# A change to a kernel

A Trainium2 kernel in raw Bass. Each change is traced through the code before it is run; then its result is given, and at the end why.

## The inputs

The reference program's inputs, by name, type and shape:

~~~text
L0_attn_a_x: float32 [8, 256, 128]
L0_attn_a_Mq: float32 [128, 512]
L0_attn_a_Mk: float32 [128, 512]
L0_attn_a_Mv: float32 [128, 128]
L0_attn_b_wq: float32 [128, 128]
L0_attn_b_w_down: float32 [128, 64]
L0_attn_b_wk_up: float32 [64, 128]
L0_attn_b_wv_up: float32 [64, 128]
L0_attn_b_wo: float32 [128, 128]
L0_ffn_w_gate: float32 [128, 8]
L0_ffn_b_gate: float32 [8]
L0_ffn_W1: float32 [8, 128, 512]
L0_ffn_b1: float32 [8, 512]
L0_ffn_W2: float32 [8, 512, 128]
L0_ffn_b2: float32 [8, 128]
~~~

## The kernel

This version passes the check below. Parts that the changes do not touch are left out, as marked.

~~~python
from contextlib import ExitStack
import numpy as np
import concourse.bass as bass
from concourse import mybir
ALU = mybir.AluOpType
ACT = mybir.ActivationFunctionType
AX = mybir.AxisListType
F32 = mybir.dt.float32
BF16 = mybir.dt.bfloat16
I32 = mybir.dt.int32
U32 = mybir.dt.uint32
P = 128
D = 128
B = 8
T = 256
NT = B * T // P
EPS = 1e-5
HA = 8
KA = 64
VA = D // HA
RT = T // HA
# ... lines 22 to 48 left out
def build(nc, x_in, Mq_in, Mk_in, Mv_in, wq_in, wdown_in, wkup_in, wvup_in, wo_in,
          wg_in, bg_in, W1_in, b1_in, W2_in, b2_in, cst_in, sel_in, out, xs_dram):
    with ExitStack() as ctx:
        def sb(name, shape, dt=F32):
            return ctx.enter_context(nc.sbuf_tensor(name, shape, dt))
        def sem(name):
            return ctx.enter_context(nc.semaphore(name))
        x = sb("x", [P, NT, D])
        xnb = sb("xnb", [P, 2, 2, D])
        xnT = sb("xnT", [D, NT + 2, P])
        xnTb = sb("xnTb", [D, 2, 2, P])
        cst = sb("cst", [P, NCST])
        def const(name):
            a, b = CST[name]
            return cst[:, a:b]
        ident = const("ident")
        stat = sb("stat", [P, 2, 2, 6])
        mv = sb("mv", [P, 2, 2, 2])
        rstd = sb("rstd", [P, 2, 2])
        consts = sb("consts", [P, 2, 2])
        Mq = sb("Mq", [D, HA * KA])
        Mk = sb("Mk", [D, HA * KA])
        Mv = sb("Mv", [D, HA * VA])
        xb = sb("xb", [D, 2, T])
        QT = sb("QT", [P, 2, HA, P])
        keys = sb("keys", [P, 2 * 2 * 4 * HA * RT])
        KH = keys[:, 0:2 * 4 * HA * RT].rearrange("p (a s j i) -> p a s j i", a=2, s=4, i=RT)
        Va = sb("Va", [P, 2, 2, HA * VA])
        E = sb("E", [P, 4, 2, 2, T])
        nmax = sb("nmax", [P, 4, 4])
# ... lines 79 to 85 stand in the diff
        b2 = sb("b2", [P, NE, D])
        wg = sb("wg", [D, NE])
        bg = sb("bg", [P, NE])
        zeros = sb("zeros", [P, D])
        lg = sb("lg", [P, 2, NE])
        lmax = sb("lmax", [P, 2])
        lsub = sb("lsub", [P, NT, NE])
        lexp = sb("lexp", [P, NT, NE])
        route_p = sb("route_p", [P, 2, NT])
        cand = sb("cand", [P, 2, NE])
        cmax = sb("cmax", [P, 2])
        onehot = sb("onehot", [P, 2, NE])
        pair = sb("pair", [P, NE])
        sofar = sb("sofar", [P, NE])
        above = sb("above", [P, NE, NT])
        tiles = sb("tiles", [P, 4, NE])
        place = sb("place", [P, 2, NE])
        mine = sb("mine", [P, 2, NE])
        pos_f = sb("pos_f", [P, 2])
        pos = sb("pos", [P, NT], U32)
        posb = sb("posb", [P, 2, 2], U32)
        past = sb("past", [P, SLOTS, NE])
        expert_f = sb("expert_f", [P, SLOTS])
# ... lines 109 to 114 left out
        xgT = sb("xgT", [D, 2, P])
        hb = sb("hb", [P, 2, MLP])
        hT = sb("hT", [P, 2, MC, P])
        yo = sb("yo", [P, 2, D])
        yg = sb("yg", [P, NT, D])
        sel = sb("sel", [P, HB, P], BF16)
        identb = sb("identb", [P, P], BF16)
        wq = sb("wq", [D, HB * DB])
        wdown = sb("wdown", [D, LAT])
        wkv = sb("wkv", [LAT, 2 * D])
        wo = sb("wo", [D, D])
        latT = sb("latT", [LAT, T])
        turn = sb("turn", [P, 2, 2, 2, D])
        rest = sb("rest", [P, 2, 2, D])
        rest2 = sb("rest2", [P, 2, 2, D])
        qs = sb("qs", [P, 2, 2, HB, 64], BF16)
        ks = sb("ks", [P, 2, 2, HB, 64], BF16)
        vst = sb("vst", [P, 2, 2, D])
        Vb = sb("Vb", [P, 2, 2, HB, 32])
        nm = sb("nm", [P, 2, HB])
        nmr = sb("nmr", [P, 2, HB])
        ms = sb("ms", [P, 2, P], BF16)
        mT = sb("mT", [P, 2, P], BF16)
# ... lines 138 to 144 stand in the diff
        kT = keys[:, :].bitcast(BF16).rearrange("p (a n h t) -> p a n h t", a=2, h=2, t=T)
        Eb = E[:, :, :, :, :].rearrange("p s h c q -> p (s h c q)")[:, 0:2 * 3 * 512].rearrange(
            "p (a k c) -> p a k c", a=2, c=512)
        pb = [ctx.enter_context(nc.psum_tensor(f"bank{i}", [P, 512], F32)) for i in range(4)]
        S4 = ctx.enter_context(nc.psum_tensor("S4", [P, 4, 512], F32))
        S = [S4[:, 0:2, :], S4[:, 2:4, :]]
        loaded = sem("loaded")
        x_loaded = [sem(f"x_loaded{g}") for g in range(4)]
        stored = sem("stored")
        norm = []
        for n in range(4):
            norm.append({k: sem(f"n{n}_{k}") for k in
                         ("stats", "go", "mv", "vareps", "rstd", "xn", "xt", "xnT")})
        a_xb = sem("a_xb")
        a_proj = sem("a_proj")
        a_evd = sem("a_evd")
        a_eva = sem("a_eva")
        a_scores = sem("a_scores")
        a_max = sem("a_max")
        a_exp = sem("a_exp")
        a_rden = sem("a_rden")
        a_vs = sem("a_vs")
        a_av = sem("a_av")
        a_ot = sem("a_ot")
        a_f = sem("a_f")
        a_x = sem("a_x")
        ffn = []
        for n in range(2):
            ffn.append({k: sem(f"f{n}_{k}") for k in
                        ("logits", "chain", "chain1", "chain2", "exp", "counts", "rank", "totals", "pos", "go",
# ... lines 175 to 195 left out
        def own(n, c):
            return n == 3 or (n == 1 and isinstance(c, int) and c >= B - 2)
# ... lines 198 to 201 left out
        def waits(eng, s, value):
            if not isinstance(value, int) or value > 0:
                eng.wait_ge(s, value)
        def live(tile):
            return not isinstance(tile, int) or 0 <= tile < SLOTS
        def there(b):
            return not isinstance(b, int) or 0 <= b < B
# ... lines 209 to 216 left out
        def router_at(b, point):
            return {(5, 0): 1, (6, 0): 2, (7, 0): 3, (7, 1): 4, (7, 2): 5, (7, 3): 6, (8, 0): 7}.get(
                (b, point) if isinstance(b, int) else None)
# ... lines 220 to 253 left out
        def _(sp):
# ... lines 255 to 275 left out
            def ffn_loads(n):
                f = ffn[n]
# ... lines 278 to 292 left out
            for c in range(B):
                sp.wait_ge(ffn[1]["x"], 2 * c + 2)
                sp.dma_start(out_view[:, 2 * c:2 * c + 2, :], x[:, 2 * c:2 * c + 2, :]).then_inc(stored, 16)
            sp.wait_ge(stored, 16 * B)
        def evacuate_a(eng, p, i, bank):
            copy = eng.tensor_copy if eng.engine == mybir.EngineType.DVE else eng.copy
            j0 = 4 * bank
            if i == 0:
                src = pb[bank][:, :].rearrange("p (j t) -> p j t", j=4)
# ... lines 302 to 304 left out
            if i == 1:
                src = pb[bank][:, :].rearrange("p (j s i) -> p j s i", j=4, s=4)
                return copy(KH[:, p, :, j0:j0 + 4, :].rearrange("p s j i -> p j s i"), src)
            src = pb[bank][:, 0:HA * 32].rearrange("p (j c d) -> p j c d", j=HA, c=2)
# ... lines 309 to 311 left out
        def _(dve):
            def norm_stats(n, c, p):
                s = norm[n]
# ... lines 315 to 321 left out
            def norm_apply(n, c, p):
                s = norm[n]
                dve.wait_ge(s["rstd"], c + 1)
                if own(n, c):
                    if n == 1:
                        dve.wait_ge(copied, len(copies))
                elif isinstance(c, int) and c < 2:
                    if n > 0:
                        dve.wait_ge(norm[n - 1]["xt"], B)
                        if n == 2:
                            dve.wait_ge(ffn[0][f"scat{p}"], 16 * (NT // 2 - 2))
                else:
                    dve.wait_ge(s["xt"], c - 1)
                    if n % 2:
                        dve.wait_ge(ffn[n // 2][f"scat{p}"], (c - p) * 16)
                for u in range(2):
                    last = dve.tensor_scalar(normed(n, c, p)[:, u, :], x[:, bass.ds(c * 2 + u, 1), :].squeeze(1),
                                             mv[:, p, u, 0:1], rstd[:, p, u:u + 1], ALU.subtract, ALU.mult)
                last.then_inc(s["xn"], 1)
            def route_logits(n, c, p, bank):
                f = ffn[n]
                chain = Chain(dve, f["chain1"])
                chain.restart(c * 7)
                dve.wait_ge(f["logits"], c + 1)
                chain.link(dve.tensor_tensor(lg[:, :, :], bank[:, 0:2 * NE].rearrange("p (t e) -> p t e", e=NE),
                                             bg[:, :].unsqueeze(1).to_broadcast([P, 2, NE]), ALU.add))
                chain.link(dve.tensor_reduce(lmax[:, :], lg[:, :, :], AX.X, ALU.max))
                lmb = lmax[:, :].unsqueeze(2).to_broadcast([P, 2, NE])
                chain.inc(dve.tensor_tensor(lsub[:, bass.ds(c * 2, 2), :], lg[:, :, :], lmb, ALU.subtract))
                chain.link(dve.tensor_tensor(cand[:, :, :], lg[:, :, :], lmb, ALU.is_equal))
                chain.link(dve.tensor_tensor(cand[:, :, :], cand[:, :, :],
                                             const("order").unsqueeze(1).to_broadcast([P, 2, NE]), ALU.mult))
                chain.link(dve.tensor_reduce(cmax[:, :], cand[:, :, :], AX.X, ALU.max))
                chain.link(dve.tensor_tensor(onehot[:, :, :], cand[:, :, :],
                                             cmax[:, :].unsqueeze(2).to_broadcast([P, 2, NE]), ALU.is_equal))
                assert chain.k == 7
                dve.tensor_tensor(pair[:, :], onehot[:, 0, :], onehot[:, 1, :], ALU.add).then_inc(f["counts"], 1)
            def route_places(n, c, p, bank):
                f = ffn[n]
# ... lines 361 to 363 left out
                chain.link(dve.tensor_tensor(place[:, 0, :], bank[:, 2 * NE:3 * NE], const("region"), ALU.add))
# ... lines 365 to 367 left out
                last = dve.tensor_copy(pos[:, bass.ds(c * 2, 2)], pos_f[:, :])
                if not own(2 * n + 1, c):
                    last = dve.tensor_copy(posb[:, p, :], pos_f[:, :])
                last.then_inc(f["pos"], 1)
                chain.link(dve.tensor_tensor(sofar[:, :], sofar[:, :], pair[:, :], ALU.add))
                assert chain.k == 5
            def router_first(n, h):
                if there(h - 2): route_logits(n, h - 2, h % 2, pb[3])
            def router_second(n, h):
                if there(h - 2): route_places(n, h - 2, h % 2, pb[3])
            def a_norm(c):
                if there(c): norm_apply(0, c, c % 2)
                if there(c + 1):
                    dve.wait_ge(x_loaded[(c + 1) // 2], 16)
                    norm_stats(0, c + 1, (c + 1) % 2)
            dve.wait_ge(pool_const, 3)
            a_norm(-1)
            dve.wait_ge(x_loaded[0], 16)
            norm_stats(0, 1, 1)
            norm_apply(0, 0, 0)
            dve.wait_ge(x_loaded[1], 16)
            norm_stats(0, 2, 0)
            norm_apply(0, 1, 1)
            def a_evacuate(b, p, i):
                dve.wait_ge(a_proj, b * 5 + 2 * i + 1)
                evacuate_a(dve, p, i, 0).then_inc(a_evd, 1)
            def a_step(b, hp, p, lag, nxt):
                g = b * 4 + hp
                dve.wait_ge(a_scores, g + 1)
                dve.tensor_reduce(nmax[:, hp, :], S4[:, 2 * (hp % 2):2 * (hp % 2) + 2, :]
                                  .rearrange("p h (c q) -> p h c q", c=2), AX.X, ALU.max,
                                  negate=True).then_inc(a_max, 1)
                if nxt and hp < 3:
# ... lines 401 to 431 stand in the diff
                xs = x[:, bass.ds(b * 2, 2), :]
                dve.tensor_tensor(xs, xs, bank[:, 0:256].rearrange("p (h c) -> p h c", h=2), ALU.add
                                  ).then_inc(a_x, 1)
            for i in range(3):
                a_evacuate(0, 0, i)
            for b in range(3):
                if b == 2:
                    dve.wait_ge(b_loaded, 112)
                for hp in range(4):
                    a_step(b, hp, b % 2, b > 0, True)
            dve.wait_ge(w_loaded, 64)
            with dve.Fori(0, 2) as h:
                for hp in range(4):
                    a_step(h * 2 + 3, hp, 1, True, True)
                for hp in range(4):
                    a_step(h * 2 + 4, hp, 0, True, True)
# ... lines 448 to 461 stand in the diff
                f = ffn[n]
                chain = Chain(dve, f["chain"])
                link = chain.link
                dve.wait_ge(f["totals"], 1)
                link(dve.tensor_tensor(above[:, :, :], pb[3][:, 3 * NE:4 * NE].unsqueeze(2).to_broadcast([P, NE, NT]),
                                       const("steps").unsqueeze(1).to_broadcast([P, NE, NT]), ALU.is_gt))
                link(dve.tensor_reduce(tiles[:, 0, :], above[:, :, :], AX.X, ALU.add))
                link(dve.tensor_tensor_scan(tiles[:, 1, :], const("ones")[:, 0:NE], tiles[:, 0, :], 0.0,
                                            ALU.mult, ALU.add))
                chain.inc(dve.tensor_tensor(past[:, :, :],
                                            const("slots").unsqueeze(2).to_broadcast([P, SLOTS, NE]),
                                            tiles[:, 1, :].unsqueeze(1).to_broadcast([P, SLOTS, NE]), ALU.is_ge))
                link(dve.tensor_scalar(skip[:, :], tiles[:, 0, :], -float(P), float(REGION), ALU.mult, ALU.add))
                chain.inc(dve.tensor_reduce(expert_f[:, :], past[:, :, :], AX.X, ALU.add))
                link(dve.tensor_tensor(skipped[:, :, 0:NE - 1], past[:, :, 0:NE - 1],
                                       skip[:, 0:NE - 1].unsqueeze(1).to_broadcast([P, SLOTS, NE - 1]), ALU.mult))
                chain.inc(dve.tensor_scalar(expert[:, :], expert_f[:, :], float(NE - 1), None, ALU.min))
                link(dve.tensor_reduce(row_f[:, :], skipped[:, :, 0:NE - 1], AX.X, ALU.add))
                dve.scalar_tensor_tensor(out=row[:, :], in0=const("slots"), scalar=float(P), in1=row_f[:, :],
                                         op0=ALU.mult, op1=ALU.add).then_inc(f["table"], 1)
            def ffn_weights(n):
                f = ffn[n]
                chain = Chain(dve, f["chain"])
# ... lines 485 to 488 left out
            def ffn_tiles(n):
                f = ffn[n]
                dve.wait_ge(f["table"], 1)
                def step(s, par, held):
# ... lines 493 to 503 left out
                    if live(s - 2):
                        e2 = dve.value_load(expert[0:1, bass.ds(s - 2, 1)], min_val=0, max_val=NE - 1)
                        dve.wait_ge(f["y"], s - 1)
                        if isinstance(s, int):
# ... lines 508 to 513 left out
            def ffn_add(n, c):
                f = ffn[n]
# ... lines 516 to 519 left out
            dve.wait_ge(ffn[0]["chain1"], 7 * B)
            dve.sem_inc(ffn[0]["exp"], 1)
# ... lines 522 to 570 left out
            def b_turn_q(b):
                dve.wait_ge(bs["p1"], b + 1)
                if not isinstance(b, int) or b > 1:
# ... lines 574 to 578 left out
            def b_round(b, p):
                n, nn, nnn, l = there(b + 1), there(b + 2), there(b + 3), there(b - 1)
                if isinstance(b, int) and b == 5:
# ... lines 582 to 585 left out
                if isinstance(b, int) and b == 7:
# ... lines 587 to 590 left out
                if isinstance(b, int) and b == 5:
                    norm_apply(3, 0, 0)
                if isinstance(b, int) and b in (5, 6):
                    norm_stats(3, b - 3, (b - 3) % 2)
                if l: b_normal(b - 1, 0)
                if isinstance(b, int) and b == 7:
                    norm_apply(3, 4, 0)
# ... lines 598 to 602 left out
                if isinstance(b, int) and b == 7:
                    norm_stats(3, 5, 1)
                if l: b_normal(b - 1, 1)
                if isinstance(b, int) and b == 7:
                    norm_apply(3, 5, 1)
                b_router(b, 1, (7,), router_second)
                if isinstance(b, int) and b == 8:
                    norm_apply(3, 6, 0)
# ... lines 611 to 628 left out
                if isinstance(b, int) and b >= 7:
# ... lines 630 to 633 left out
                if isinstance(b, int) and b in (5, 6):
                    for c in ((1, 2) if b == 5 else (3,)):
                        norm_apply(3, c, c % 2)
            def b_router(b, point, rounds, what):
                if isinstance(b, int) and b in rounds:
                    what(1, router_at(b, point))
            chain0 = Chain(dve, bs["chain0"])
            for c in range(B + 1):
                if c < B:
                    ffn_add(0, c)
                    dve.wait_ge(ffn[0]["x"], 2 * c + 2)
                    norm_stats(2, c, c % 2)
                if c > 0:
                    norm_apply(2, c - 1, (c - 1) % 2)
# ... lines 648 to 657 left out
            norm_apply(3, B - 1, 1)
# ... lines 659 to 661 left out
            dve.wait_ge(ffn[1]["chain1"], 7 * B)
            dve.sem_inc(ffn[1]["exp"], 1)
# ... lines 664 to 669 left out
        def _(act):
            def norm_out(n, c, p, bank):
                s = norm[n]
                act.wait_ge(s["xt"], c + 1)
                if n % 2:
                    dst = xnTb[:, p, :, :]
                elif c < 2:
                    dst = xb[:, c, :].rearrange("p (u t) -> p u t", u=2)
                else:
                    dst = xnT[:, 2 * c:2 * c + 2, :]
                act.copy(dst, bank[:, 0:T].rearrange("p (t c) -> p t c", t=2)).then_inc(s["xnT"], 1)
            norm_out(0, 0, 0, pb[2])
            norm_out(0, 1, 1, pb[3])
            def a_evacuate(b, p, i):
                act.wait_ge(a_proj, b * 5 + 2 * i + 2)
                evacuate_a(act, p, i, 1).then_inc(a_eva, 1)
            def a_step(b, hp, p, lag, nxt):
                g = b * 4 + hp
                act.wait_ge(a_max, g + 1)
                if lag:
                    act.wait_ge(a_av, g - 3)
                    act.wait_ge(a_rden, g - 3)
                for h in range(2):
                    for c in range(2):
                        k = 2 * h + c
                        last = act.activation(E[:, hp, h, c, :], S[hp % 2][:, h, c * T:(c + 1) * T], ACT.Exp,
                                              bias=nmax[:, hp, k:k + 1], accum_out=den[:, hp, k:k + 1])
# ... lines 697 to 704 stand in the diff
                    if 4 * b + hp == 0:
                        act.wait_ge(loaded, 64)
                        act.wait_ge(sel_loaded, 16)
                    act.copy(*copies[4 * b + hp]).then_inc(copied, 1)
            for i in range(2):
                a_evacuate(0, 0, i)
            for b in range(3):
                for hp in range(4):
                    a_step(b, hp, b % 2, b > 0, True)
            with act.Fori(0, 2) as h:
                for hp in range(4):
                    a_step(h * 2 + 3, hp, 1, True, True)
                for hp in range(4):
                    a_step(h * 2 + 4, hp, 0, True, True)
            for hp in range(4):
                a_step(7, hp, 1, True, False)
            def ffn_exp(n):
                f = ffn[n]
                act.wait_ge(f["exp"], 1)
                act.activation(lexp[:, :, :], lsub[:, :, :], ACT.Exp).then_inc(f["exp"], 1)
            def ffn_tiles(n):
                f = ffn[n]
                def step(s, par, held):
                    if live(s - 3):
                        at = act.value_load(row[0:1, bass.ds(s - 3, 1)], min_val=0, max_val=ROWS - P)
                    if live(s - 1):
                        act.wait_ge(f["ht"], s)
                        waits(act, f["y"], s - 2)
                        act.activation(hT[:, 1 - par, :, :], S4[:, 3 - par, :].rearrange("p (c t) -> p c t", c=MC),
                                       ACT.Relu).then_inc(f["hT"], 1)
                    if live(s - 3):
                        act.wait_ge(f["yo"], s - 2)
# ... lines 737 to 742 stand in the diff
            def b_latent(b):
                act.wait_ge(bs["p1"], b + 1)
                waits(act, bs["p2"], b)
                act.copy(latT[:, :], pb[0][0:LAT, T:2 * T]).then_inc(bs["latT"], 1)
            def b_v(b, p):
                act.wait_ge(bs["p2"], b + 1)
                src = pb[0][:, :].rearrange("p (u i h d) -> p u i h d", u=2, i=2, d=DB)
                waits(act, bs["vb"], b - 1)
                act.copy(vst[:, p, :, :].rearrange("p u (h d) -> p u h d", d=DB), src[:, :, 1, :, :]).then_inc(bs["v"], 1)
            def b_qT(b, p, i):
                act.wait_ge(bs["tq"], b * 2 + i + 1)
                src = pb[0][:, :].bitcast(BF16).rearrange("p (n t) -> p n t", n=4)
                act.copy(qT[:, p, 4 * i:4 * i + 4, :], src).then_inc(bs["qT"], 1)
            def b_kT(b, p, i):
                act.wait_ge(bs["tk"], b * 2 + i + 1)
                src = pb[0][64:128, :].bitcast(BF16).rearrange("p (n t) -> p n t", n=4)
                act.copy(kT[64:128, p, 4 * i:4 * i + 4, 1, :], src).then_inc(bs["kTa"], 1)
            def b_exp(b, q):
                act.wait_ge(bs["st"], b * 4 + q + 1)
                waits(act, bs["pv"], b * 4 + q - 1)
                act.activation(Eb[:, q % 2, :, :], S4[:, 0:3, :], ACT.Exp, scale=SCALE_B).then_inc(bs["exp"], 1)
            def b_outT(b, p, q):
                act.wait_ge(bs["pv"], b * 4 + q + 1)
                act.copy(OTb[:, p, q, :], pb[1][:, 0:T]).then_inc(bs["ot"], 1)
            def b_round(b, p):
                n, nnn, c, l = there(b + 1), there(b + 3), there(b), there(b - 1)
# ... lines 769 to 792 left out
            def b_router(b, point):
                h = router_at(b, point)
                if h is not None:
                    norm_out(3, h - 1, (h - 1) % 2, pb[2])
            for c in range(B):
                norm_out(2, c, c % 2, pb[2 + c % 2])
# ... lines 799 to 801 left out
            norm_out(3, B - 1, 1, pb[2])
# ... lines 803 to 805 left out
        def _(pool):
# ... lines 807 to 810 left out
            pool.memset(xnT[:, NT:NT + 2, :], 0.0).then_inc(pool_const, 1)
            pool.wait_ge(pool_const, 5)
            def inverse_deviation(n, c, p):
                s = norm[n]
                pool.wait_ge(s["mv"], c + 1)
                pool.tensor_tensor(rstd[:, p, :], mv[:, p, :, 1], consts[:, 0, :], ALU.add).then_inc(s["vareps"], 1)
                pool.wait_ge(s["vareps"], c + 1)
                pool.tensor_tensor(rstd[:, p, :], rstd[:, p, :], consts[:, 1, :], ALU.pow).then_inc(s["rstd"], 1)
            def scatter(n, c, p):
                f = ffn[n]
                pool.wait_ge(f["pos"], c + 1)
                pool.sem_inc(f["go"], 1)
                for u in range(2):
                    place = pos[:, 2 * c + u:2 * c + u + 1] if own(2 * n + 1, c) else posb[:, p, u:u + 1]
                    pool.indirect_dma_start(out=xs_dram, out_offset=bass.IndirectOffsetOnAxis(place, 0),
                                            in_=normed(2 * n + 1, c, p)[:, u, :], in_offset=None).then_inc(f[f"scat{p}"], 16)
            for c in range(3):
                inverse_deviation(0, c, c % 2)
            pool.memset(Vb[:, :, :, :, :], 0.0).then_inc(bs["const"], 1)
            pool.memset(ms[:, :, :], 0.0).then_inc(bs["const"], 1)
            pool.wait_ge(bs["const"], 2)
            pool.memset(Vb[:, :, :, :, DB:DB + 1], 1.0).then_inc(bs["const"], 1)
            def a_stage(b, p):
                pool.tensor_tensor(xb[:, p, :].rearrange("p (u t) -> p u t", u=2), xnT[:, bass.ds(b * 2, 2), :],
                                   zeros[:, :].unsqueeze(1).to_broadcast([P, 2, P]), ALU.add).then_inc(a_xb, 1)
            def a_values(g, q, p, reuse):
                pool.wait_ge(a_rden, g + 1)
                if reuse:
                    pool.wait_ge(a_av, g - 3)
                v = Va[:, p, :, :].unsqueeze(1).to_broadcast([P, 2, 2, HA * VA])
                r = rden[:, q, :].rearrange("p (h c) -> p h c", h=2).unsqueeze(3).to_broadcast([P, 2, 2, HA * VA])
                pool.tensor_tensor(vs[:, q, :, :, :], v, r, ALU.mult).then_inc(a_vs, 1)
            def a_batch(b, p, lag, ahead):
                for hp in range(4):
                    if hp == 0:
                        pool.wait_ge(a_evd, b * 3 + 3)
                    if hp == (3 if isinstance(b, int) and b < 3 else 0) and ahead:
                        pool.wait_ge(a_proj, b * 5 + 5)
                        if isinstance(b, int):
                            pool.wait_ge(norm[0]["xnT"], b + 3)
# ... lines 851 to 863 stand in the diff
                a_batch(h * 2 + 3, 1, True, True)
                a_batch(h * 2 + 4, 0, True, True)
            a_batch(7, 1, True, False)
            inverse_deviation(1, 7, 1)
            scatter(0, 6, 0)
            scatter(0, 7, 1)
            pool.wait_ge(ffn[0]["table"], 1)
            pool.memset(sofar[:, :], 0.0).then_inc(pool_const, 1)
            pool.wait_ge(a_scores, 4 * B)
            pool.memset(keys[:, :], 0.0).then_inc(bs["zero"], 1)
            def gather(n, c):
                f = ffn[n]
                for t in (2 * c, 2 * c + 1):
                    pool.indirect_dma_start(out=yg[:, t, :], out_offset=None, in_=xs_dram,
                                            in_offset=bass.IndirectOffsetOnAxis(pos[:, t:t + 1], 0)
                                            ).then_inc(gathered[c], 16)
            def all_out(n):
                f = ffn[n]
                pool.wait_ge(f["out0"], 16 * ((SLOTS + 1) // 2))
                pool.wait_ge(f["out1"], 16 * (SLOTS // 2))
            all_out(0)
            for c in range(B + 1):
                if c < B:
                    gather(0, c)
                if c > 0:
                    inverse_deviation(2, c - 1, (c - 1) % 2)
            def b_stage(b, p):
                pool.tensor_tensor(xb[:, p, :].rearrange("p (u t) -> p u t", u=2), xnT[:, bass.ds(b * 2, 2), :],
                                   zeros[:, :].unsqueeze(1).to_broadcast([P, 2, P]), ALU.add).then_inc(bs["xb"], 1)
            def b_split(b, p):
# ... lines 894 to 897 left out
                if isinstance(b, int) and b == 1:
# ... lines 899 to 924 left out
            def b_round(b, p):
                if isinstance(b, int) and b == 5:
                    for c in range(2):
                        inverse_deviation(3, c, c)
                if there(b + 1):
                    b_place_v(b + 1, 1 - p)
                if there(b + 2):
                    b_split(b + 2, p)
                if isinstance(b, int) and b in (5, 6):
                    inverse_deviation(3, b - 3, (b - 3) % 2)
                if there(b + 4):
                    pool.wait_ge(bs["latT"], b + 3)
                    b_stage(b + 4, p)
                if there(b + 1):
                    b_maxima(b + 1)
                if isinstance(b, int) and b == 6:
                    scatter(1, 0, 0)
                if isinstance(b, int) and b == 7:
                    inverse_deviation(3, 4, 0)
                    scatter(1, 1, 1)
                    inverse_deviation(3, 5, 1)
                    for c in (2, 3):
                        scatter(1, c, c % 2)
                    inverse_deviation(3, 6, 0)
                    scatter(1, 4, 0)
                if isinstance(b, int) and b == 8:
                    inverse_deviation(3, 7, 1)
                    scatter(1, 5, 1)
            pool.wait_ge(norm[2]["xnT"], B)
# ... lines 954 to 962 left out
        def _(pe):
            def norm_transpose(n, c, p, bank):
                s = norm[n]
                pe.wait_ge(s["xn"], c + 1)
                if n % 2 == 0 and not (n == 0 and c < 2):
                    waits(pe, s["xnT"], c - (0 if n == 0 else 1))
                for u in range(2):
                    last = pe.transpose(bank[:, u * P:(u + 1) * P], normed(n, c, p)[:, u, :], ident)
                last.then_inc(s["xt"], 1)
            def logits(n, c, p, bank):
                pe.wait_ge(norm[2 * n + 1]["xnT"], c + 1)
                for u in range(2):
                    last = pe.matmul(bank[:, u * NE:(u + 1) * NE], xnTb[:, p, u, :], wg[:, :], start=True, stop=True)
                last.then_inc(ffn[n]["logits"], 1)
            def ranks(n, c, bank):
                f = ffn[n]
                pe.wait_ge(f["counts"], c + 1)
                waits(pe, f["chain2"], c * 5)
                pe.matmul(bank[:, 2 * NE:3 * NE], const("ones"), sofar[:, :], start=True, stop=False)
                pe.matmul(bank[:, 2 * NE:3 * NE], const("before"), pair[:, :], start=False, stop=True
                          ).then_inc(f["rank"], 1)
            def totals(n):
                f = ffn[n]
# ... lines 986 to 989 left out
            norm_transpose(0, 0, 0, pb[2])
            norm_transpose(0, 1, 1, pb[3])
            def a_project(b, p, i, free):
                if i == 0:
                    if isinstance(b, int) and b < 2:
                        pe.wait_ge(norm[0]["xnT"], b + 1)
                    else:
                        pe.wait_ge(a_xb, b - 1)
                for bank in range(2 if i < 2 else 1):
                    if free and bank == 0:
                        pe.wait_ge(a_evd, b * 3 + i)
                    if free and bank == 1:
                        pe.wait_ge(a_eva, b * 2 + i)
                    dst = pb[bank]
                    if i < 2:
                        M = (Mq, Mk)[i]
                        for j in range(4):
                            for h in range(2):
                                jq = 4 * bank + j
                                last = pe.matmul(dst[64 * h:64 * h + 64, j * P:(j + 1) * P],
                                                 M[:, jq * KA:(jq + 1) * KA], xb[:, p, h * P:(h + 1) * P],
                                                 start=True, stop=True)
                    else:
                        for j in range(HA):
                            for g in range(4):
                                last = pe.matmul(dst[32 * g:32 * g + 32, 32 * j:32 * j + 32],
                                                 xb[:, p, j * RT:(j + 1) * RT],
                                                 Mv[:, :].rearrange("p (c g d) -> p c g d", c=2, g=4)[:, :, g, :],
                                                 start=True, stop=True)
                    last.then_inc(a_proj, 1)
            def a_values_out(g, q):
                pe.wait_ge(a_vs, g + 1)
                for h in range(2):
                    for c in range(2):
                        for jp in range(4):
                            last = pe.matmul(pb[2][32 * jp:32 * jp + 32, 64 * h:64 * h + 64],
# ... lines 1026 to 1036 stand in the diff
                g = b * 4 + hp
                if hp >= 2 or lag:
                    pe.wait_ge(a_exp, g - 1)
                if hp == 0:
                    pe.wait_ge(a_evd, b * 3 + 3)
                    pe.wait_ge(a_eva, b * 2 + 2)
                for c in range(2):
                    for h in range(2):
                        rows = slice(64 * h, 64 * h + 64)
                        last = pe.matmul(S[hp % 2][:, h, c * T:(c + 1) * T],
                                         KH[rows, p, hp, 4 * c:4 * c + 4, :],
                                         QT[rows, p, :, hp * RT:(hp + 1) * RT], start=True, stop=True)
# ... lines 1049 to 1069 stand in the diff
            for i in range(3):
                a_project(0, 0, i, i > 0)
            for b in range(3):
                if b == 2:
                    pe.wait_ge(b_loaded, 112)
                for hp in range(4):
                    a_step(b, hp, b % 2, b > 0, True)
            pe.wait_ge(w_loaded, 64)
            with pe.Fori(0, 2) as h:
                for hp in range(4):
                    a_step(h * 2 + 3, hp, 1, True, True)
                for hp in range(4):
                    a_step(h * 2 + 4, hp, 0, True, True)
            for hp in range(4):
# ... lines 1084 to 1094 stand in the diff
            ranks(0, 7, pb[3])
            totals(0)
            def ffn_tiles(n):
                f = ffn[n]
                pe.wait_ge(f["table"], 1)
                def step(s, par, held):
                    e, before, e2 = None, *(held or (None, None))
                    if live(s - 2) and e2 is None:
                        e2 = pe.value_load(expert[0:1, bass.ds(s - 2, 1)], min_val=0, max_val=NE - 1)
                    if live(s):
                        e = pe.value_load(expert[0:1, bass.ds(s, 1)], min_val=0, max_val=NE - 1)
                    def fetch():
                        if isinstance(s, int):
                            pe.wait_ge(f[f"in{1 - par}"], 16 * ((s + 1) // 2 + 1))
                        else:
                            pe.wait_ge(f[f"in{1 - par}"], (s + 1 - (1 - par)) * 8 + 16)
                        waits(pe, f["xgT"], s + 1)
                        pe.transpose(pb[0][:, 0:P], xg[:, 1 - par, :], ident).then_inc(f["xt"], 1)
                    first = isinstance(s, int) and s == 0
                    if live(s + 1) and not first:
                        fetch()
                    if live(s):
                        pe.wait_ge(f["xgT"], s + 1)
# ... lines 1118 to 1139 left out
            def b_q(b, p):
                if isinstance(b, int) and b < 2:
                    pe.wait_ge(norm[2]["xnT"], b + 1)
# ... lines 1143 to 1219 left out
            def b_round(b, p):
                n, nn, nnn, c, l = there(b + 1), there(b + 2), there(b + 3), there(b), there(b - 1)
# ... lines 1222 to 1240 left out
                if n and router_at(b, 0) is not None:
                    pe.wait_ge(norm[3]["xnT"], router_at(b, 0))
                    waits(pe, ffn[1]["pos"], router_at(b, 0) - 1)
# ... lines 1244 to 1294 left out
            def router_first(h):
# ... lines 1296 to 1301 left out
                if there(h - 2):
                    waits(pe, ffn[1]["pos"], h - 2)
                    logits(1, h - 2, h % 2, pb[3])
                if there(h - 1):
                    waits(pe, norm[3]["xnT"], h - 1)
                    norm_transpose(3, h - 1, (h - 1) % 2, pb[2])
            def router_second(h):
                if there(h - 2):
                    ranks(1, h - 2, pb[3])
            def b_router(b, point, rounds, what):
                if isinstance(b, int) and b in rounds:
# ... lines 1313 to 1317 left out
            for c in range(B):
                norm_transpose(2, c, c % 2, pb[2 + c % 2])
# ... lines 1320 to 1333 left out
def _constants():
# ... lines 1335 to 1337 left out
    cols["pick"] = np.concatenate([np.eye(P) * ((i // VA) % 2 == jj)[:, None] for jj in range(2)], 1)
# ... lines 1339 to 1382 left out
~~~

## The check

Each version is built for the chip and then run in the instruction-level simulator with its race detector on. The run must end, and the outputs must be finite and agree with the reference within bounds. A version can fail by a data race, a semaphore race, a deadlock, NaN or inf, wrong values, a read of memory that it has not written, or a refusal by the build. The simulator fills memory that was never written with NaN and refuses most reads of bytes that still belong to an earlier tile.

## Change 1, to the kernel above

~~~diff
--- before.py
+++ after.py
@@ -79,7 +79,7 @@
         den = sb("den", [P, 4, 4])
         rden = sb("rden", [P, 4, 4])
         vs = sb("vs", [P, 4, 2, 2, HA * VA])
-        OT = sb("OT", [P, 2, 2, 4, RT])
+        OT = sb("OT", [P, 2, 2, 2, 4, RT])
         W1 = sb("W1", [D, NE, MLP])
         W2 = sb("W2", [P, NE, MC, D])
         b1 = sb("b1", [P, NE, MLP])
@@ -138,7 +138,7 @@
         rsum = sb("rsum", [P, 2, HB])
         OTb = vs[:, :, :, :, :].rearrange("p s h c n -> p (s h c n)").rearrange(
             "p (a q t) -> p a q t", a=2, t=T)
-        spare = OT[:, :, :, :, :].rearrange("p h j s i -> p (h j s i)").rearrange("p (k u c) -> p k u c", k=2, u=2)
+        spare = OT[:, 0, :, :, :, :].rearrange("p h j s i -> p (h j s i)").rearrange("p (k u c) -> p k u c", k=2, u=2)
         att, attT = spare[:, 0, :, :], spare[:, 1, :, :]
         qT = QT[:, :, :, :].rearrange("p a j t -> p (a j t)").bitcast(BF16).rearrange(
             "p (a n t) -> p a n t", a=2, t=T)
@@ -401,31 +401,31 @@
                     a_evacuate(b + 1, 1 - p, hp)
                 if hp or lag:
                     a_recip(b * 4 + hp - 1, (hp + 3) % 4)
-                if hp == 2 and lag:
-                    a_add(b - 1)
                 if hp >= 2 or lag:
-                    a_outT(g - 2, (hp + 2) % 4)
+                    a_outT(g - 2, (hp + 2) % 4, p if hp >= 2 else 1 - p)
                 if isinstance(b, int) and 4 * b + hp + 2 < B:
                     if 4 * b + hp + 3 < B:
                         dve.wait_ge(x_loaded[(4 * b + hp + 3) // 2], 16)
                         norm_stats(0, 4 * b + hp + 3, (hp + 3) % 2)
                     norm_apply(0, 4 * b + hp + 2, hp % 2)
                 if hp == 0 and there(b - 2):
+                    norm_apply(1, b - 2, p)
+                if hp == 1 and there(b - 2):
                     route_logits(0, b - 2, p, pb[3])
-                if hp == 1 and there(b - 2):
+                if hp == 2 and there(b - 2):
                     route_places(0, b - 2, p, pb[3])
-                if hp == 2 and there(b - 1):
+                if hp == 3 and lag:
+                    a_add(b - 1)
+                if hp == 3 and there(b - 1):
                     dve.wait_ge(a_x, b)
                     dve.sem_inc(norm[1]["go"], 1)
                     norm_stats(1, b - 1, 1 - p)
-                if hp == 3 and there(b - 1):
-                    norm_apply(1, b - 1, 1 - p)
             def a_recip(g, q):
                 dve.wait_ge(a_exp, g + 1)
                 dve.reciprocal(rden[:, q, :], den[:, q, :]).then_inc(a_rden, 1)
-            def a_outT(g, q):
+            def a_outT(g, q, p):
                 dve.wait_ge(a_av, g + 1)
-                dve.tensor_copy(OT[:, :, :, q, :], pb[2][:, 0:128].rearrange("p (h j i) -> p h j i", h=2, j=2)
+                dve.tensor_copy(OT[:, p, :, :, q, :], pb[2][:, 0:128].rearrange("p (h j i) -> p h j i", h=2, j=2)
                                 ).then_inc(a_ot, 1)
             def a_add(b, bank=pb[3]):
                 dve.wait_ge(a_f, b + 1)
@@ -448,14 +448,15 @@
             for hp in range(4):
                 a_step(7, hp, 1, True, False)
             a_recip(31, 3)
-            a_outT(30, 2)
-            route_logits(0, 6, 0, pb[3])
-            a_outT(31, 3)
+            a_outT(30, 2, 1)
+            norm_apply(1, 6, 0)
+            a_outT(31, 3, 1)
             a_add(7, pb[0])
             dve.wait_ge(a_x, 8)
             norm_stats(1, 7, 1)
+            route_logits(0, 6, 0, pb[3])
+            norm_apply(1, 7, 1)
             route_places(0, 6, 0, pb[3])
-            norm_apply(1, 7, 1)
             route_logits(0, 7, 1, pb[3])
             route_places(0, 7, 1, pb[3])
             def ffn_table(n):
@@ -697,8 +698,8 @@
                 last.then_inc(a_exp, 1)
                 if nxt and hp < 2:
                     a_evacuate(b + 1, 1 - p, hp)
-                if hp == 3 and there(b - 1):
-                    norm_out(1, b - 1, 1 - p, pb[3])
+                if hp == 0 and there(b - 2):
+                    norm_out(1, b - 2, p, pb[3])
                 if isinstance(b, int) and 4 * b + hp + 2 < B:
                     norm_out(0, 4 * b + hp + 2, hp % 2, pb[3])
                 if isinstance(b, int) and 4 * b + hp < len(copies):
@@ -737,6 +738,7 @@
                         act.dma_start(xs_dram[bass.ds(at, P), :], yo[:, 1 - par, :]
                                       ).then_inc(f[f"out{1 - par}"], 16)
                 slot_steps(act, step, SLOTS + 2)
+            norm_out(1, 6, 0, pb[1])
             norm_out(1, 7, 1, pb[1])
             ffn_exp(0)
             ffn_tiles(0)
@@ -851,13 +853,13 @@
                         a_stage(b + 2, p)
                     if isinstance(b, int) and 4 * b + hp + 3 < B:
                         inverse_deviation(0, 4 * b + hp + 3, (hp + 3) % 2)
-                    a_values(b * 4 + hp, hp, p, lag)
-                    if hp == 2 and there(b - 1):
-                        inverse_deviation(1, b - 1, 1 - p)
-                    if hp == (3 if isinstance(b, int) and b == 2 else 2) and there(b - 2):
+                    if hp == 3 and there(b - 2):
                         if isinstance(b, int) and b == 2:
                             pool.wait_ge(slots_zero, 16)
                         scatter(0, b - 2, p)
+                    if hp == 3 and there(b - 1):
+                        inverse_deviation(1, b - 1, 1 - p)
+                    a_values(b * 4 + hp, hp, p, lag)
             for b in range(3):
                 a_batch(b, b % 2, b > 0, True)
             with pool.Fori(0, 2) as h:
@@ -1026,11 +1028,11 @@
                                              vs[:, q, h, c, 32 * jp:32 * jp + 32],
                                              E[:, q, h, c, 64 * jp:64 * jp + 64], start=(c == 0), stop=(c == 1))
                 last.then_inc(a_av, 1)
-            def a_final(b, bank=pb[3]):
+            def a_final(b, p, bank=pb[3]):
                 pe.wait_ge(a_ot, b * 4 + 4)
                 for h in range(2):
                     for jj in range(2):
-                        last = pe.matmul(bank[:, h * P:(h + 1) * P], OT[:, h, jj, :, :],
+                        last = pe.matmul(bank[:, h * P:(h + 1) * P], OT[:, p, h, jj, :, :],
                                          const("pick")[:, jj * P:(jj + 1) * P], start=(jj == 0), stop=(jj == 1))
                 last.then_inc(a_f, 1)
             def a_step(b, hp, p, lag, nxt):
@@ -1049,21 +1051,21 @@
                 last.then_inc(a_scores, 1)
                 if nxt and hp < 3:
                     a_project(b + 1, 1 - p, hp, True)
-                if hp == 2 and lag:
+                if hp >= 2 or lag:
+                    if not (hp == 2 and not lag):
+                        pe.wait_ge(a_ot, g - 2)
+                    a_values_out(g - 2, (hp + 2) % 4)
+                if hp == 0 and there(b - 2):
+                    pe.wait_ge(a_x, b - 1)
+                    norm_transpose(1, b - 2, p, pb[3])
+                if hp == 1 and there(b - 2): logits(0, b - 2, p, pb[3])
+                if hp == 2 and there(b - 2): ranks(0, b - 2, pb[3])
+                if hp == 3 and lag:
                     if there(b - 2):
                         pe.wait_ge(ffn[0]["pos"], b - 1)
                     if isinstance(b, int) and b == 1:
                         pe.wait_ge(norm[0]["xnT"], B)
-                    a_final(b - 1)
-                if hp >= 2 or lag:
-                    if not (hp == 2 and not lag):
-                        pe.wait_ge(a_ot, g - 2)
-                    a_values_out(g - 2, (hp + 2) % 4)
-                if hp == 0 and there(b - 2): logits(0, b - 2, p, pb[3])
-                if hp == 1 and there(b - 2): ranks(0, b - 2, pb[3])
-                if hp == 3 and there(b - 1):
-                    pe.wait_ge(a_x, b)
-                    norm_transpose(1, b - 1, 1 - p, pb[3])
+                    a_final(b - 1, 1 - p)
                 if isinstance(b, int) and 4 * b + hp + 2 < B:
                     norm_transpose(0, 4 * b + hp + 2, hp % 2, pb[3])
             pe.wait_ge(pool_const, 5)
@@ -1084,11 +1086,14 @@
                 a_step(7, hp, 1, True, False)
             pe.wait_ge(a_ot, 30)
             a_values_out(30, 2)
-            logits(0, 6, 0, pb[3])
+            norm_transpose(1, 6, 0, pb[1])
             pe.wait_ge(a_ot, 31)
             a_values_out(31, 3)
-            a_final(7, pb[0])
+            a_final(7, 1, pb[0])
+            pe.wait_ge(ffn[0]["pos"], 6)
+            logits(0, 6, 0, pb[3])
             ranks(0, 6, pb[3])
+            pe.wait_ge(norm[1]["xnT"], 7)
             norm_transpose(1, 7, 1, pb[1])
             pe.wait_ge(ffn[0]["pos"], 7)
             logits(0, 7, 1, pb[3])
~~~

### Trace

1. Hunks in diff order.
 - `OT` gains a leading dimension of 2, which adds 2*2*4*32*4 = 2048 bytes per partition; `spare` becomes a view of `OT[:, 0]`.
 - DVE `a_step`: `norm_apply(1, b-2, p)` moves to hp 0, `route_logits` to hp 1, `route_places` to hp 2, and `a_add(b-1)` with `norm_stats(1, b-1)` stands at hp 3. `a_outT` takes a parity.
 - DVE tail is reordered around `norm_apply(1, 6, 0)`.
 - ACT: `norm_out(1, b-2, p, pb[3])` at hp 0, plus `norm_out(1, 6, 0, pb[1])` in the tail.
 - Pool: `scatter(0, b-2)`, then `inverse_deviation(1, b-1)`, both at hp 3 before `a_values`.
 - PE: `a_final(b, p)` at hp 3; transpose, logits and ranks at hp 0, 1, 2. The tail uses `pb[1]` for the transpose of chunk 6.

2. `OT` shapes. `OT[:, p, :, :, q, :]` is [P, h 2, j 2, i 32], matching the source `pb[2][:, 0:128]`. `OT[:, p, h, jj, :, :]` is 128 contiguous columns. `spare` still has 512 elements, split 2 x 2 x 128. The growth is 2 KiB; the full total depends on constants left out.

3. `OT` parity. At hp >= 2, g-2 lies in batch b, so p; at hp 0 and 1 it lies in b-1, so 1-p. For b=1, hp 0 and 1 store groups 2 and 3 in parity 0, and `a_final(0, 0)` reads parity 0. The tail stores groups 30 and 31 in parity 1 and `a_final(7, 1, pb[0])` reads parity 1. Each element is written before its read, since `pe.wait_ge(a_ot, b * 4 + 4)` counts four stores per batch.

4. Can a store overwrite an `OT` half still being read? Batch b writes parity p first at hp 2. Its last reader is `a_final(b-2)`, issued in batch b-1 at hp 3, and DVE waited for `a_f` >= b-1 in `a_add(b-2)`. The concurrent `a_final(b-1)` at hp 3 reads the other half. Closed.

5. Bank `pb[3]` in a middle batch, b=4.
 - hp 0: `pe.wait_ge(a_x, 3)` puts the transpose of c=2 after `a_add(2)`, which read the bank in batch 3.
 - ACT copies it out and increments `xnT` to 3.
 - hp 1: `logits` waits `xnT` >= 3, then writes columns 0:2NE.
 - hp 2: `ranks` waits `counts` >= 3, which comes after the DVE reads of those columns.
 - hp 3: `a_final(3)` waits `pos` >= 3, after `route_places(0, 2)` has read the ranks.
 No two engines hold the bank together.

6. First trips. At b=1, `norm_transpose(0, 6)` and `(0, 7)` use `pb[3]` at hp 0 and 1; `a_final(0)` at hp 3 waits `norm[0]["xnT"]` >= 8. At b=2, hp 0, the wait is `a_x` >= 1, so `a_add(0)` has finished. Chunk 0 of norm 1 is normalized with an integer c, so DVE waits `norm[0]["xt"]` >= 8 before reusing `xnb` parity 0.

7. Does chunk 1, now handled in the Fori with c = 2h+1, lose a wait? It takes the else branch: `xt` >= c-1 = 0 and `scat1` >= (c-p)*16 = 0 at h=0. Parity 1 of `xnb` was last read by the norm 0 transpose of chunk 7, already covered by DVE's wait for 8 at b=2. At h=1, c=3 needs `xt` >= 2 and `scat1` >= 32, which is the two DMAs of chunk 1 at 16 each. Chunk 5 at batch 7 needs 64, for chunks 1 and 3. Those scatters were issued in earlier Pool batches, so the waits both suffice and can be met. They also cover the reuse of `posb`.

8. `mv` and `rstd` by parity. `norm_stats(1, b-1, 1-p)` at hp 3 overwrites what `norm_apply(1, b-3)` used at hp 0 of batch b-1. DVE is strict FIFO by the Trainium skill's PSUM page, so the older read, issued a batch earlier, is covered by DVE's own wait for `a_x` >= b just before, whose increment is on the later `a_add(b-1)`. Pool writes `rstd` only after `mv` for the new chunk. `norm_apply(1, b-2, p)` uses the other parity from `norm_stats(1, b-1, 1-p)`. The body of `norm_stats` is left out, but any wait on norm 1's `xn` up to b-1 is met, because `norm_apply(1, b-2)` stands at hp 0.

9. Cycle check on Pool at hp 3. `scatter(0, b-2)` needs `pos` from DVE hp 2. `inverse_deviation(1, b-1)` needs DVE hp 3, whose `a_add` needs PE `a_final`. PE reaches that after `a_values_out(4b+1)`, needing `a_vs` 4b+2, which Pool issued at hp 1. `a_final` needs `a_ot` >= 4b, met at DVE hp 1. Only then does Pool run `a_values(4b+3)`, whose `a_rden` comes at the next DVE hp 0 before `norm_apply`, and whose first consumer is PE hp 1 of the next batch. There is no cycle. ACT's exponentials wait only on groups three back.

10. Tail on PE. `a_values_out(30)` needs `a_vs` 31, then the transpose of chunk 6 needs `xn` 7. DVE reaches `norm_apply(1, 6, 0)` after `a_outT(30)`, and its `rstd` 7 comes from Pool in batch 7 hp 3. `pb[1]` is free: PE waited `a_eva` >= 16 at batch 7 hp 0 and no projection follows. `a_values_out(31)` waits `a_ot` 31. `a_final(7, 1, pb[0])` needs `a_ot` 32, which DVE gives right after.

11. Is `logits(0, 6)` on `pb[3]` ordered after `a_add(6)`? The printed wait on `pos` >= 6 alone does not say so. The chain does: `logits` waits `xnT` >= 7, which follows `xn` 7, which follows `rstd` 7, which follows `norm_stats(1, 6)` behind DVE's wait on `a_x` 7. Closed.

12. Rest of the tail. DVE does `a_add(7)`, statistics of 7, `route_logits(0, 6)`, `norm_apply(1, 7)`, `route_places(0, 6)`. PE does `logits`, `ranks(0, 6)` (counts 7), then waits `xnT` 7 before the second transpose into `pb[1]`, which protects ACT's read. That transpose needs `xn` 8, given before `route_places`. `rstd` 8 comes from Pool after `a_values(31)` and before `scatter(0, 6)`, so nothing circles. ACT runs chunk 6 then 7, in `xt` order. `logits(0, 7)` waits `pos` 7 and `xnT` 8.

13. Chunks 6 and 7 take the `own` buffers, and both are still normalized with integer c behind the `copied` wait. Chunk 6 now comes later than before, so no earlier reader is overtaken by the move.

14. Forecast. The riskiest new access is the tail's `logits(0, 6)` into `pb[3]` after `a_final(6)`, closed by the `xnT` wait in `logits` and the chain behind it. The `OT` halves, waits and counts all agree. A pass is expected; the remaining doubt sits in the left-out bodies of `norm_stats` and the space total.

Verdict before the run: it passes the check (chance of passing: 85 in 100).

### Result

The version passed the check. It also gave the right result on a Trainium2 chip.

## Why change 1 passed

A near version failed with a data race:

~~~text
RaceCondition: Single-core race (core 0)
WRITE(OT) without proper synchronization with prior op READ(OT) which is PE instruction #337, but this WRITE is only synchronized with PE instructions through #336.
Prior Instruction I-5264 :  PE Matmult wait:S[a_ot]>=4 out=[dt.float32@bank3_set:[[512, 128], [1, 128]]] in=[dt.float32@cst_set+128:[[791, 128], [1, 128]], dt.float32@OT_set:[[512, 128], [1, 128]]] start_tensor_calc=True stop_tensor_calc=False tile_size=(128, 128) tile_position=(0, 0) 
Current Instruction I-433 : DVE TensorCopy wait:S[a_av]>=6 out=[dt.float32@OT_set+32:[[512, 128], [128, 4], [1, 32]]] in=[dt.float32@bank2_set:[[512, 128], [1, 128]]]  update:S[a_ot]++1
~~~

From that version to this one (the hunks that bear on the fault; 3 others are left out):

~~~diff
--- before.py
+++ after.py
@@ -80,5 +80,5 @@
         rden = sb("rden", [P, 4, 4])
         vs = sb("vs", [P, 4, 2, 2, HA * VA])
-        OT = sb("OT", [P, 2, 2, 4, RT])
+        OT = sb("OT", [P, 2, 2, 2, 4, RT])
         W1 = sb("W1", [D, NE, MLP])
         W2 = sb("W2", [P, NE, MC, D])
@@ -403,5 +403,5 @@
                     a_recip(b * 4 + hp - 1, (hp + 3) % 4)
                 if hp >= 2 or lag:
-                    a_outT(g - 2, (hp + 2) % 4)
+                    a_outT(g - 2, (hp + 2) % 4, p if hp >= 2 else 1 - p)
                 if isinstance(b, int) and 4 * b + hp + 2 < B:
                     if 4 * b + hp + 3 < B:
@@ -424,7 +424,7 @@
                 dve.wait_ge(a_exp, g + 1)
                 dve.reciprocal(rden[:, q, :], den[:, q, :]).then_inc(a_rden, 1)
-            def a_outT(g, q):
+            def a_outT(g, q, p):
                 dve.wait_ge(a_av, g + 1)
-                dve.tensor_copy(OT[:, :, :, q, :], pb[2][:, 0:128].rearrange("p (h j i) -> p h j i", h=2, j=2)
+                dve.tensor_copy(OT[:, p, :, :, q, :], pb[2][:, 0:128].rearrange("p (h j i) -> p h j i", h=2, j=2)
                                 ).then_inc(a_ot, 1)
             def a_add(b, bank=pb[3]):
@@ -1029,9 +1029,9 @@
                                              E[:, q, h, c, 64 * jp:64 * jp + 64], start=(c == 0), stop=(c == 1))
                 last.then_inc(a_av, 1)
-            def a_final(b, bank=pb[3]):
+            def a_final(b, p, bank=pb[3]):
                 pe.wait_ge(a_ot, b * 4 + 4)
                 for h in range(2):
                     for jj in range(2):
-                        last = pe.matmul(bank[:, h * P:(h + 1) * P], OT[:, h, jj, :, :],
+                        last = pe.matmul(bank[:, h * P:(h + 1) * P], OT[:, p, h, jj, :, :],
                                          const("pick")[:, jj * P:(jj + 1) * P], start=(jj == 0), stop=(jj == 1))
                 last.then_inc(a_f, 1)
@@ -1066,5 +1066,5 @@
                     if isinstance(b, int) and b == 1:
                         pe.wait_ge(norm[0]["xnT"], B)
-                    a_final(b - 1)
+                    a_final(b - 1, 1 - p)
                 if isinstance(b, int) and 4 * b + hp + 2 < B:
                     norm_transpose(0, 4 * b + hp + 2, hp % 2, pb[3])
~~~

The delicate place is `OT`. `a_final(b-1)` now runs at hp 3, after the `a_values_out(g - 2)` of the same step, so DVE may already be storing the current batch while PE still reads the last one. `OT[:, p, :, :, q, :]` and `OT[:, p, h, jj, :, :]` keep the batches in separate halves. Reuse two batches later is ordered: `a_final(b-2)` increments `a_f` to b-1, and `a_add(b-2)` waits for it on DVE before batch b's first store.

The near version had one half. Its message pairs `a_final(0)` (`a_ot` >= 4, reading `OT`) with `a_outT(5, 1)` (`a_av` >= 6, `OT_set+32`, q 1) at b=1, hp 3. That store waits only for `a_values_out(5)`, PE through #336; #337 is the reader behind it. By the code, group 4's store had also replaced q 0 before that read: `a_values_out(5)` waits `a_ot` >= 5. That would give wrong values; no run shows it.

The starting kernel put `a_final(b-1)` at hp 2 before `a_values_out`, so `a_outT(4)`'s wait for `a_av` >= 5 protected the single half. The rule, from code and message: a wait covers PE instructions up to the incrementing one, not later ones.

The trace in hindsight. Step 4 decided it: the concurrent `a_final(b-1)` "reads the other half", and reuse waits for `a_f` >= b-1. Recounted, it holds, as does step 3's parity.

Step 9 is false in "wait only on groups three back": each also waits `a_max` >= g+1, its own group, and `a_av` and `a_rden` >= g-3 mean group g-4, four back. Its no-cycle finding stands.

Step 14 named the tail's `logits(0, 6)` as riskiest; the near version broke at `OT`.

Step 8 rested on the left-out `norm_stats` body, step 6 on the unprinted `normed`, and step 2 left the space total open. The result settles these for this version: it built, passed the check and was right on the chip.

To carry over. When a read is moved behind the instruction whose semaphore releases the next writer of the same buffer, check that the writer waits for an increment on the moved reader or on a later compute instruction of its engine, or that the buffer has a second half and that reuse of each half waits for such an increment.
